# A change to a kernel

A Trainium2 kernel in raw Bass. Each change is traced through the code before it is run; then its result is given, and at the end why.

## The inputs

From the reference program:

~~~python
kernel_name = 'mk_seq_postln_d2_jaxref_r8_d6b08e'
~~~

The reference program's inputs, by name, type and shape:

~~~text
L0_attn_embedding: float32 [4, 1024, 128]
L0_attn_Wq: float32 [128, 128]
L0_attn_bq: float32 [128]
L0_attn_Wk: float32 [128, 128]
L0_attn_bk: float32 [128]
L0_attn_Wv: float32 [128, 128]
L0_attn_bv: float32 [128]
L0_attn_Wo: float32 [128, 128]
L0_attn_bo: float32 [128]
L0_ffn_wqkv: float32 [2, 128, 1536]
L0_ffn_q_scale: float32 [2, 64]
L0_ffn_k_scale: float32 [2, 64]
L0_ffn_wo: float32 [2, 512, 128]
L0_ffn_ln_g: float32 [2, 128]
L0_ffn_ln_b: float32 [2, 128]
L0_ffn_w1: float32 [2, 128, 682]
L0_ffn_b1: float32 [2, 682]
L0_ffn_w2: float32 [2, 341, 128]
L0_ffn_b2: float32 [2, 128]
L1_attn_ln_w: float32 [128]
L1_attn_ln_b: float32 [128]
L1_attn_w_q: float32 [128, 128]
L1_attn_w_kv: float32 [128, 256]
L1_attn_w_o: float32 [128, 128]
L1_attn_theta: float32 []
L1_ffn_w_gate: int32 [384, 128]
L1_ffn_w_up: int32 [384, 128]
L1_ffn_w_down: int32 [128, 384]
~~~

## The kernel

This version passes the check below. Parts that the changes do not touch are left out, as marked.

~~~python
from contextlib import ExitStack
import numpy as np
import concourse.bass as bass
from concourse import mybir
ACT = mybir.ActivationFunctionType
ALU = mybir.AluOpType
AX = mybir.AxisListType
F32 = mybir.dt.float32
BF16 = mybir.dt.bfloat16
I32 = mybir.dt.int32
P = 128
B = 4
S = 1024
D = 128
T = B * S
TILES = T // P
CH = 512
CT = CH // P
H = 16
HD = D // H
VW = 32
# ... lines 22 to 24 left out
WH = 8
WD = 64
INNER = WH * WD
WINDOW = 64
KEYS = WINDOW + P
PAIRS = WH // 2
HALF = WH // 2
HIDDEN = 341
HW = HD + 1
SQ2 = HD * HD
QUADS = HD * (HD + 1) // 2
# ... lines 36 to 41 left out
    def __init__(self, eng, sem, per, i, passed=None):
        self.eng, self.sem, self.per, self.i, self.n, self.passed = eng, sem, per, i, 0, passed
# ... lines 44 to 53 left out
class Scope:
# ... lines 55 to 59 left out
    def ps(self, name, shape, dt=F32):
        return self.ctx.enter_context(self.nc.psum_tensor(f"{self.tag}_{name}", shape, dt))
    def sem(self, name):
        handle = self.nc.alloc_semaphore(name=f"{self.tag}_{name}")
        if not self.handles:
            self.signals.callback(self.clear)
        self.handles.append(handle)
        return handle
# ... lines 68 to 80 left out
        for sem in self.sems:
            eng.wait_ge(sem, self.count)
class Kept:
    LOADS = 8 + 2 * (5 + 14) + 5 + 3
    def __init__(self, nc, ctx, early):
        s = Scope(nc, ctx, "kept")
        self.nc = nc
        self.ident_in, self.arrived, self.ready = s.sem("ident_in"), s.sem("arrived"), s.sem("ready")
        self.ident = s.sb("ident", [P, P])
        self.wqkv = s.sb("wqkv", [P, 3 * D])
        self.wo = s.sb("wo", [P, D])
        self.gain, self.bias = s.sb("gain", [P, 1]), s.sb("bias", [P, 1])
        self.raw = s.sb("raw", [P, 3, 3 * P], I32)
# ... lines 94 to 101 left out
        self.pos = s.sb("pos", [P, S // P])
        self.basef = s.sb("basef", [P, HD // 2])
        self.hi16 = s.sb("hi16", [P, 1], BF16)
        self.ang = s.sb("ang", [P, 4, S // P, HD // 2])
        self.trig = s.sb("trig", [P, 2, S // P, HD // 2])
        self.rt = s.sb("rt", [P, 4, S // P, HD])
        self.rope = s.sb("rope", [P, 2, S])
        self.wswap = s.sb("wswap", [P, D])
# ... lines 110 to 115 left out
        self.token_rows = s.sb("token_rows", [P, TILES, D])
        self.mixer_in = {"N": s.sb("N", [P, 2, CT, D]), "HT": s.sb("HT", [P, 2, CH]), "mhalf": s.sb("mhalf", [P, CT]),
# ... lines 118 to 123 left out
        self.wo0 = s.sb("wo0", [P, D])
        self.bo0 = s.sb("bo0", [P, D])
        self.local = [{"wqkv": s.sb(f"wqkv{n}", [P, 3 * INNER]), "wo": s.sb(f"lwo{n}", [P, PAIRS, D]),
                       "scales": s.sb(f"scales{n}", [P, 2, WD]), "tab": s.sb(f"tab{n}", [P, 4, S // P, WD])} for n in range(2)]
        self.ffn = [{"wg": s.sb(f"wg{n}", [P, HIDDEN]), "wu": s.sb(f"wu{n}", [P, HIDDEN]), "wd": s.sb(f"wd{n}", [P, 3, D]),
                     "own": s.sb(f"own{n}", [P, 8]), "b2r": s.sb(f"b2r{n}", [P, D])} for n in range(2)]
        self.rows = s.sb("rows", [P, 2, S // P, H, HD])
    def load_ident(self, eng, a):
        eng.dma_start(self.ident[:, :], a["ident"]).then_inc(self.ident_in, 16)
    def load(self, eng, a, share):
        def bring(dst, src):
            eng.dma_start(dst, src).then_inc(self.arrived, 16)
        if share == 0:
# ... lines 137 to 143 left out
            for layer in range(2):
                k = self.local[layer]
                bring(k["wqkv"][:, :], a["L0_ffn_wqkv"][layer])
# ... lines 147 to 172 left out
    def prepare_tables(self, pool, layer):
        pool.wait_ge(self.arrived, 16 * self.LOADS)
        nc, half_d, k = self.nc, WD // 2, self.local[layer]
        for z in range(2):
            cos, sin = k["tab"][:, 2 * z, :, :], k["tab"][:, 2 * z + 1, :, :]
            g = k["scales"][:, z, :].rearrange("p (a d) -> p a d", a=1)
            nc.gpsimd.tensor_tensor(cos, cos, g.broadcast_to([P, S // P, WD]), ALU.mult).then_inc(self.ready, 1)
# ... lines 180 to 245 left out
    def spread_rows(self, pool):
        pool.wait_ge(self.rope_ready, 8)
        for z in range(2):
            one = self.rt[:, z].rearrange("p t (a d) -> p t a d", a=1)
            self.nc.gpsimd.tensor_copy(self.rows[:, z], one.broadcast_to([P, S // P, H, HD])).then_inc(self.spread, 1)
# ... lines 251 to 321 left out
    def prepare_casts(self, pool):
# ... lines 323 to 327 left out
        for e in range(2):
            nc.gpsimd.tensor_copy(self.wswap[:, e:D:2], self.wqkv[:, 1 - e:D:2]).then_inc(self.ready, 1)
# ... lines 330 to 338 left out
        last = nc.vector.bn_stats(stats[:, t, :], x[:, t, :])
# ... lines 340 to 342 left out
        last = nc.vector.bn_aggr(mv[:, t, :], stats[:, t, :])
    st.then_wait(last)
    return nc.vector.tensor_scalar(veps[:, :], mv[:, :, 1], EPS, None, ALU.add)
def phase_l0_project(nc, s, kept, a, x, wq, bq, wk, bk, wv, bv, q_parts, k_parts, v_all, zero_rows, zeros_d, operands):
# ... lines 347 to 350 left out
    with s.ctx:
        ident, bvr = kept.ident, kept.mixer_in["N"][:, 0, 0, :]
        w = {n: s.sb("w" + n, [P, D]) for n in "qkv"}
        bias = {n: s.sb("b" + n, [P, 1]) for n in "qk"}
        bqs = s.sb("bqs", [P, 1])
        X = s.sb("X", [P, 2, CT, D])
        XT = s.sb("XT", [P, 2, CH])
        F = {n: s.sb("f" + n, [P, 2, CH]) for n in "qk"}
        R = s.sb("R", [P, CH])
        PT = {n: s.sb("pt" + n, [P, 2, 3, CH], BF16) for n in "qk"}
        pT = [s.ps(f"pT{j}", [P, CH]) for j in range(2)]
        pM = {n: [s.ps(f"p{n}{j}", [P, CH]) for j in range(2)] for n in "qkv"}
        qk_in, v_in = s.sem("qk_in"), s.sem("v_in")
        zeroed = s.sem("zeroed")
        bias_scaled = s.sem("bias_scaled")
        cleared = s.sem("cleared")
        first_in, batch_in = s.sem("first_in"), s.sem("batch_in")
# ... lines 368 to 370 left out
        made = {n: s.sem("made" + n) for n in "qkv"}
        taken = {n: s.sem("taken" + n) for n in "qkv"}
# ... lines 373 to 375 left out
        with nc.Block() as block:
            RUNS = [(0, 3), (3, 2), (5, 1)]
            def keys_of(eng, b, signal, cols=slice(0, S)):
                for part, (band, n) in enumerate(RUNS):
                    first = GROUP_ROWS * (b // GB) + band * HD
                    of_head = k_parts[part:part + 1, 0:HD, b * S + cols.start:b * S + cols.stop]
# ... lines 382 to 442 left out
            def _(pe):
# ... lines 444 to 450 left out
                def project(c):
                    pe.wait_ge(xt_ready, c + 1)
                    for n in "qk":
                        if c > 1:
                            pe.wait_ge(taken[n], c - 1)
                        nc.tensor.matmul(pM[n][c % 2][:, :], w[n][:, :], XT[:, c % 2, :], start=True, stop=True).then_inc(made[n], 1)
# ... lines 457 to 473 left out
            def _(act):
# ... lines 475 to 478 left out
                def take_turned(c):
# ... lines 480 to 482 left out
                    nc.scalar.copy(XT[:, c % 2, :], pT[c % 2][:, :]).then_inc(xt_ready, 1)
# ... lines 484 to 540 left out
class ProjectTail:
# ... lines 542 to 545 left out
        self.nc, self.kept, self.attn, self.landing, self.following = nc, kept, attn, landing, following
# ... lines 547 to 549 left out
        self.room, self.AT = kept.mixer_in, kept.mixer_in["HT"]
        self.pX, self.pY = pX, [None] * self.HALF + [pS[y // 2][:, y % 2, :] for y in range(4)]
# ... lines 552 to 555 left out
    def banks(self, slot):
        for i in range(self.HALF):
            self.pY[i] = self.pX[slot][:, :]
        return [self.pX[(slot + 1) % 3], self.pX[(slot + 2) % 3]]
# ... lines 560 to 599 left out
    def take(self, eng, copy, i, pT):
        eng.wait_ge(self.turned, i + 1)
        if i > 1:
            eng.wait_ge(self.made, i - 1)
        copy(self.AT[:, i % 2, :], pT[i % 2][:, :]).then_inc(self.at_ready, 1)
# ... lines 605 to 618 left out
    def add(self, dve, i):
# ... lines 620 to 622 left out
        self.nc.vector.tensor_tensor(x, self.pY[i].rearrange("p (t d) -> p t d", t=CT), x, ALU.add).then_inc(self.added, 1)
# ... lines 624 to 687 left out
def phase_l0_heads(nc, s, ended, kept, a, q_parts, k_parts, v_all, attn, operands, x_out_d, landing, following):
    UNITS = 2 * H
    NT = S // P
    HQ = S // 2
# ... lines 692 to 694 left out
    RING = 3
# ... lines 696 to 701 left out
    with s.ctx:
        ident = kept.ident
        Q, K, V = operands
        E = [s.sb(f"E{j}", [P, B, HQ]) for j in range(SLOTS)]
# ... lines 706 to 710 left out
        O = s.sb("O", [P, HQ])
        OS = s.sb("OS", [P, HQ])
        inv = s.sb("inv", [P, QT, B])
        last_inv = s.sb("last_inv", [P, QT, B])
        ones = s.sb("ones", [P, 1])
        minus = s.sb("minus", [P, 1])
        pS = [s.ps(f"pS{j}", [P, 2, HQ]) for j in range(2)]
        pX = [s.ps(f"pX{j}", [P, S // 2]) for j in range(RING)]
        pO = s.ps("pO", [P, HQ])
        loaded = s.sems("loaded", R)
        v_ready = s.sems("v_ready", R)
        scored = s.sems("scored")
        exped = s.sems("exped")
        summed = s.sems("summed", SLOTS)
# ... lines 725 to 752 left out
        class Banks:
            def __init__(self):
                self.at, self.last = 0, ["top"] * RING
            def take(self, kind="top"):
                slot, held = self.at % RING, self.last[-RING]
                back = RING - 1 - sum(k != "top" for k in self.last[len(self.last) - RING:])
                self.at += 1
                self.last.append(kind)
                return slot, held, back
# ... lines 762 to 767 left out
        with nc.Block() as block:
# ... lines 769 to 820 left out
            def _(pool):
# ... lines 822 to 832 left out
                nc.gpsimd.memset(ones[:, :], 1.0).then_inc(constants, 1)
# ... lines 834 to 878 left out
            def _(pe):
                banks = Banks()
# ... lines 881 to 977 left out
                pT = tail.banks(banks.at % RING)
# ... lines 979 to 988 left out
            def _(act):
                banks = Banks()
                kept.sines(act)
                load(act, 1, 1, K, k_parts, 1)
                def take_sums(n):
                    act.wait_ge(summed[LAST], (NT // SLOTS) * (n.n + 1))
                    act.wait_ge(o_turned, n.n)
                    nc.scalar.copy(O[:, :], pO[:, :]).then_inc(o_ready, 1)
                def take_neg(m):
# ... lines 998 to 1001 left out
                    nc.scalar.copy(negp[m.z][:, :], pX[slot][0:MAX_ROWS * ROWS, 0:P]).then_inc(neg_split[m.z], 1)
                def take_out(n):
# ... lines 1004 to 1006 left out
                    nc.scalar.copy(OS[:, :], pX[slot][:, :]).then_inc(o_taken, 1)
# ... lines 1008 to 1010 left out
                def unit(n, before, after, after2):
                    for g in range(NT):
                        act.wait_ge(summed[g % SLOTS], (NT // SLOTS) * n.n + g // SLOTS)
                        for k in range(2):
                            act.wait_ge(scored[k], NT * n.n + g + 1)
                            nc.scalar.activation(E[g % SLOTS][:, 2 * k:2 * k + 2, :], pS[k][:, :, :], ACT.Exp).then_inc(exped[k], 1)
# ... lines 1017 to 1032 left out
                pT = tail.banks(banks.at % RING)
# ... lines 1034 to 1036 left out
            def _(dve):
                banks = Banks()
                def top(m, q):
                    if q == 0:
                        dve.wait_ge(folded[m.z], m.h)
                    for k in range(2):
                        slot, _, _ = banks.take()
                        dve.wait_ge(crossed, TOPS * m.n + 2 * q + k + 1)
                        nc.vector.tensor_reduce(top2[m.z][:, ROW_ORDER[q], k:k + 1], pX[slot][:, :], AX.X, ALU.max).then_inc(topped, 1)
# ... lines 1046 to 1084 left out
class LocalStart:
    def __init__(self, nc, s, kept, x_pad):
        self.nc, self.kept, self.x_pad = nc, kept, x_pad
        tiles = kept.rows[:, :, :, :, :].rearrange("p z t h d -> p z t (h d)")
        self.Hs, self.HT, self.Y = tiles[:, 0, 0:4, :], tiles[:, 1, 0:3, :], tiles[:, 1, 4:6, :]
        self.h_in = s.sems("h_in", 4)
        self.turned, self.ht_ready = s.sem("turned"), s.sem("ht_ready")
# ... lines 1092 to 1099 left out
    def take(self, act, bank):
        act.wait_ge(self.turned, 1)
        self.nc.scalar.copy(self.HT[:, 0, :], bank[:, 0:P]).then_inc(self.ht_ready, 1)
# ... lines 1103 to 1108 left out
class FfnFeed:
    def __init__(self, nc, room, s, mids, first_rows, weights):
        self.nc, self.mids, self.first_rows, self.weights = nc, mids, first_rows, weights
        self.room = {n: room.sb(n, shape) for n, shape in (
            ("H", [P, 2, CT, D]), ("X0", [P, 2, CT, D]), ("X1", [P, 2, CT, D]), ("HT", [P, 2, CH]), ("mhalf", [P, CT]),
            ("stats", [P, CT, 6]), ("mv", [P, 2, 2, CT, 2]), ("veps", [P, 2, 2, CT]), ("rstd", [P, 2, 2, CT]))}
        self.h_in, self.x_in = s.sems("h_in_f"), s.sems("x_in_f")
        self.mhalf_set, self.in_step, self.stats_passed = s.sem("mhalf_set_f"), s.sem("in_step"), s.sem("stats_passed")
        self.var_in, self.rstd_in, self.h_normed, self.turned, self.ht_ready = (
            s.sem(n) for n in ("var_in", "rstd_in", "h_normed", "turned_f", "ht_ready_f"))
# ... lines 1119 to 1136 left out
    def load_x(self, sp, n):
        layer, nn = n // self.CHUNKS, n % self.CHUNKS
        for r, x in enumerate(self.residuals(layer)):
            sp.dma_start(self.room[f"X{r}"][:, n % 2], self.rows(x, nn)).then_inc(self.x_in[n % 2], 16)
    def halves(self, pool):
        self.nc.gpsimd.memset(self.room["mhalf"][:, :], -0.5).then_inc(self.mhalf_set, 1)
# ... lines 1143 to 1171 left out
def phase_layers(nc, tensors, signals, kept, start, arrived, feed, pad, into_mixer, ended):
    NT = S // P
    RING = 4
# ... lines 1175 to 1177 left out
    KT = -(-HIDDEN // P)
# ... lines 1179 to 1182 left out
    X = s.sb("X", [P, 2, D])
    Hs, HT, Y = start.Hs, start.HT, start.Y
# ... lines 1185 to 1188 left out
    C = s.sb("C", [P, 2, 2, INNER])
    N = s.sb("N", [P, 2, 2, INNER])
    V = s.sb("V", [P, 2, INNER])
    VA = s.sb("VA", [P, 2, INNER])
    QT = s.sb("QT", [P, PAIRS, P])
    KTT = s.sb("KT", [P, PAIRS, 2, 2, WINDOW])
    nb = s.sb("nb", [P, 2, WH])
    tot, rec = (s.sb(n, [P, WH]) for n in ("tot", "rec"))
    E = s.sb("E", [P, 2, PAIRS, P])
    ET = s.sb("ET", [P, 2, PAIRS, P])
    OT = s.sb("OT", [P, PAIRS, P])
    G = [s.sb(f"G{k}", [P, CH]) for k in range(KT)]
    U = [s.sb(f"U{k}", [P, 2, CH]) for k in range(KT)]
    FY = s.sb("FY", [P, 2, CT, D])
    stats = s.sb("stats", [P, CT, 6])
    mv = s.sb("mv", [P, 2, CT, 2])
    veps, rstd, shift = (s.sb(n, [P, 2, CT]) for n in ("veps", "rstd", "shift"))
    pS = [s.ps(f"pS{u}", [P, 2, PAIRS, P]) for u in range(2)]
    pQK = s.ps("pQK", [P, 2, INNER])
    pV = s.ps("pV", [P, INNER])
    pO = s.ps("pO", [P, PAIRS, P])
    banks = [[pS[u][:, z, :, :].rearrange("p a c -> p (a c)") for z in range(2)] for u in range(2)] + [[pQK[:, z, :] for z in range(2)]]
    pY = pO[:, :, :].rearrange("p a c -> p (a c)")
    token_rows = kept.token_rows[:, :, :].rearrange("p (c t) d -> p c t d", t=CT)
    s = signals
    mhalf_set = s.sem("mhalf_set")
    cleared, least_set = s.sem("cleared"), s.sem("least_set")
    h_in, turned, ht_ready = start.h_in, start.turned, start.ht_ready
    x_in, stored = s.sems("x_in"), s.sems("stored")
    v_low, v_high = s.sems("v_low"), s.sems("v_high")
    (qk_made, v_made, v_ready, squared, summed, clamped, inv_ready, spun,
     added, rotated, qk_turned, q_ready, k_ready, scored, biased, weighed, ot_ready, y_made, y_ready) = (
        s.sem(n) for n in "qk_made v_made v_ready squared summed clamped inv_ready spun "
        "added rotated qk_turned q_ready k_ready scored biased weighed ot_ready y_made y_ready".split())
# ... lines 1223 to 1225 left out
        s.sem(n) for n in ("down_made", "down_taken", "var_out", "rstd_out", "shift_out", "done"))
# ... lines 1227 to 1238 left out
    class Chunk:
# ... lines 1240 to 1244 left out
        def pair(self, k):
# ... lines 1246 to 1258 left out
        before = [(m, j) for m in range(n, -1, -1) for j in range(KT - 1, -1, -1) if (m, j) < (n, k) and CHUNK[m].pair(j) == p]
# ... lines 1260 to 1263 left out
    def run(layer, n, *ops):
        for op, offset, *rest in ops:
            if 0 <= n + offset < TILES:
                op(Tile(TILES * layer + n + offset), *rest)
# ... lines 1268 to 1271 left out
    with nc.Block() as block:
        @block.sync
        def _(sp):
# ... lines 1275 to 1290 left out
            def keep_low(t):
                sp.wait_ge(v_ready, t.k + 1)
                reach(sp, weighed, t.k - 1)
                sp.dma_start(VA[0:WINDOW, t.u, :], V[0:WINDOW, t.u, :]).then_inc(v_low[t.u], 16)
            def keep_high(t):
                if t.k + 1 < ALL:
                    sp.wait_ge(v_ready, t.k + 1)
                    reach(sp, weighed, t.k)
                    sp.dma_start(VA[WINDOW:P, 1 - t.u, :], V[WINDOW:P, t.u, :]).then_inc(v_high[1 - t.u], 16)
# ... lines 1300 to 1305 left out
            def store_x(n):
                sp.wait_ge(down_taken, n + 1)
                sp.dma_start(feed.rows(pad["l0"][:, 1:1 + S, :], n), token_rows[:, n]).then_inc(x_stored[n % 2], 16)
# ... lines 1309 to 1349 left out
        def _(pe):
            def turn(t):
                if t.k == 0:
                    return
                pe.wait_ge(h_in[t.ring], 32 * (t.per(RING) + 1))
                reach(pe, ht_ready, t.k)
                if t.kk == 0:
                    n, k = [(m, j) for m in range(CHUNKS) for j in range(KT) if CHUNK[m].pair(j) == 2][-1]
                    pe.wait_ge(hid_ready, KT * n + k + 1)
                    dst = pQK[:, 0, 0:P]
                elif t.kk < 3:
                    if t.layer:
                        pe.wait_ge(feed.ht_ready, CHUNKS * t.layer)
# ... lines 1363 to 1369 left out
            def qk(t):
                pe.wait_ge(ht_ready, t.k + 1)
# ... lines 1372 to 1375 left out
            def v(t):
                reach(pe, v_ready, t.k)
                if t.kk == 0:
                    pe.wait_ge(ht_ready, t.k + 3)
                nc.tensor.matmul(pV[:, :], HT[:, t.turn, :], t.wqkv[:, 2 * INNER:3 * INNER], start=True, stop=True).then_inc(v_made, 1)
# ... lines 1381 to 1388 left out
            def score(t):
                if t.k == 0:
                    pe.wait_ge(cleared, 2)
                pe.wait_ge(q_ready, t.k + 1)
# ... lines 1393 to 1414 left out
            def weigh(t):
                for r in range(2):
                    pe.wait_ge(et_ready[r], t.k + 1)
                pe.wait_ge(ht_ready, min(t.k + 5, TILES * (t.layer + 1)))
# ... lines 1419 to 1446 left out
            def up(n, k):
                m, p, before = CHUNK[n], CHUNK[n].pair(k), last_use(n, k)
                tiles = TILES * (m.layer + 1)
                pe.wait_ge(feed.ht_ready, n + 1)
                if before:
                    pe.wait_ge(hid_ready, KT * before[0] + before[1] + 1)
# ... lines 1453 to 1458 left out
                nc.tensor.matmul(banks[p][0][0:rows, :], m.wg[:, k * P:k * P + rows], feed.room["HT"][:, m.u, :], start=True, stop=True)
                nc.tensor.matmul(banks[p][1][0:rows, :], m.wu[:, k * P:k * P + rows], feed.room["HT"][:, m.u, :], start=True, stop=True)\
                    .then_inc(made, 1)
            def down(n):
                m = CHUNK[n]
                pe.wait_ge(hid_ready, KT * (n + 1))
# ... lines 1465 to 1494 left out
            def forward(layer):
# ... lines 1496 to 1515 left out
                if following:
                    run(layer + 1, -2, (turn, 3))
                up(n + 1, 1)
                down(n)
                if following:
                    run(layer + 1, -1, (qk, 2))
                up(n + 1, 2)
                if following:
                    run(layer + 1, -1, (turn, 3), (v, 1))
                down(n + 1)
            for layer in range(LAYERS):
# ... lines 1527 to 1532 stand in the diff
                if t.k == 0:
# ... lines 1534 to 1537 left out
                src = pQK[:, 0, 0:P] if t.kk == 0 else pV[:, t.kk * P:(t.kk + 1) * P] if t.kk < 3 else pO[:, 1, :]
                nc.scalar.copy(HT[:, t.turn, :], src).then_inc(ht_ready, 1)
            def square(t):
                act.wait_ge(qk_made, t.k + 1)
                reach(act, summed, t.k)
                nc.scalar.activation(SQ[:, :, :], pQK[:, :, :], ACT.Square).then_inc(squared, 1)
            def take_q(t):
                act.wait_ge(qk_turned, t.k + 1)
                reach(act, scored, t.k)
                nc.scalar.copy(QT[:, :, :], pS[t.u][:, 0, :, :]).then_inc(q_ready, 1)
            def take_k(t):
                act.wait_ge(qk_turned, t.k + 1)
                reach(act, scored, t.k)
                nc.scalar.copy(KTT[:, :, :, t.u, :], pS[t.u][:, 1, :, :].rearrange("p a (w c) -> p a w c", w=2)).then_inc(k_ready, 1)
            def take_o(t):
                act.wait_ge(weighed, t.k + 1)
                reach(act, y_made, t.k)
                nc.scalar.copy(OT[:, :, :], pO[:, :, :]).then_inc(ot_ready, 1)
# ... lines 1556 to 1563 left out
            def take_et(t, r):
                act.wait_ge(e_turned[r], t.k + 1)
                reach(act, weighed, t.k)
                nc.scalar.copy(ET[:, r, :, :], pS[t.u][:, r, :, :]).then_inc(et_ready[r], 1)
            def gate(n, k):
                m = CHUNK[n]
                act.wait_ge(made, KT * n + k + 1)
                reach(act, hid_ready, KT * (n - 1) + k + 1 if n else 0)
                rows = width[k]
                nc.scalar.activation(G[k][0:rows, :], banks[m.pair(k)][0][0:rows, :], ACT.Gelu, bias=m.own[0:rows, k:k + 1]).then_inc(gated, 1)
# ... lines 1574 to 1595 left out
            def forward(layer):
# ... lines 1597 to 1613 left out
                if following:
                    run(layer + 1, -3, (square, 3))
                gate(n + 1, 0)
                if following:
                    run(layer + 1, -3, (take_h, 4))
# ... lines 1619 to 1621 left out
                if following:
                    run(layer + 1, -2, (square, 3))
                gate(n + 1, 2)
                if following:
                    run(layer + 1, -2, (take_h, 4))
# ... lines 1627 to 1638 stand in the diff
            nc.gpsimd.memset(VA[:, 0, :], 0.0).then_inc(cleared, 1)
            nc.gpsimd.memset(sums[:, :, 1], 1e-24).then_inc(least_set, 1)
# ... lines 1641 to 1663 left out
            def power_out(n):
# ... lines 1665 to 1667 left out
                nc.gpsimd.tensor_tensor(rstd[:, m.u], veps[:, m.u], feed.room["mhalf"][:, :], ALU.pow).then_inc(rstd_out, 1)
# ... lines 1669 to 1696 left out
        def _(dve):
# ... lines 1698 to 1719 left out
            def take_v(t):
# ... lines 1721 to 1724 left out
                nc.vector.tensor_copy(V[:, t.u, :], pV[:, :]).then_inc(v_ready, 1)
# ... lines 1726 to 1739 left out
            def add_x(t):
# ... lines 1741 to 1743 left out
                nc.vector.tensor_tensor(Y[:, t.u, :], pO[:, 0, :], X[:, t.u, :], ALU.add).then_inc(y_ready, 1)
            def feed_take(n):
# ... lines 1746 to 1748 left out
                nc.vector.tensor_scalar(feed.room["HT"][:, m.u, :], m.turned_in(), m.own[:, 2 * KT:2 * KT + 1], m.own[:, 2 * KT + 1:2 * KT + 2],
                                        ALU.mult, ALU.add).then_inc(feed.ht_ready, 1)
            def hidden(n, k):
                m, rows = CHUNK[n], width[k]
                dve.wait_ge(gated, KT * n + k + 1)
# ... lines 1754 to 1756 left out
            def add_rows(n):
# ... lines 1758 to 1763 left out
                nc.vector.tensor_tensor(dst, pY.rearrange("p (t d) -> p t d", t=CT), feed.room["X0"][:, m.u], ALU.add).then_inc(down_taken, 1)
# ... lines 1765 to 1853 left out
class IntStart:
    def __init__(self, nc, s, sems, kept, hidden):
        self.nc, self.kept, self.hidden, self.KT = nc, kept, hidden, hidden // P
        self.weights = {"wg": s.sb("wg", [P, hidden]), "wu": s.sb("wu", [P, hidden]), "wd": s.sb("wd", [P, self.KT, D])}
        self.room = {"HT": s.sb("HT", [P, 2, CH])}
        self.rows = kept.token_rows[:, :, :].rearrange("p (c t) d -> p c t d", t=CT)
        self.weights_turned, self.weights_ready, self.turned, self.ht_ready = (
            sems.sem(n) for n in ("weights_turned", "weights_ready", "turned", "ht_ready"))
# ... lines 1862 to 1866 left out
    def take_weights(self, dve, banks):
        w = self.weights
        for z, dst in enumerate((w["wg"][:, :], w["wu"][:, :], w["wd"][:, :, :].rearrange("p t d -> p (t d)"))):
            dve.wait_ge(self.weights_turned, z + 1)
            self.nc.vector.tensor_copy(dst, banks[z][:, 0:self.hidden]).then_inc(self.weights_ready, 1)
    def turn(self, pe, bank, ident, n=0):
        if n > 0:
            pe.wait_ge(self.ht_ready, n)
# ... lines 1875 to 1877 left out
    def take(self, dve, bank, n=0):
        dve.wait_ge(self.turned, n + 1)
        self.nc.vector.tensor_copy(self.room["HT"][:, n % 2, :], bank).then_inc(self.ht_ready, 1)
def phase_ffn(nc, s, start, ended, kept, weights, c, gate, hidden, ln, norm_out, by_act, x_out_d=None, arrived=None, landing=None, following=None):
    KT = -(-hidden // P)
    width = [min(P, hidden - k * P) for k in range(KT)]
    CHUNKS = T // CH
    with s.ctx:
# ... lines 1886 to 1888 left out
        HT = start.room["HT"]
        token_rows = kept.token_rows[:, :, :].rearrange("p (c t) d -> p c t d", t=CT)
        G = [s.sb(f"G{k}", [P, CH]) for k in range(KT)]
        U = [s.sb(f"U{k}", [P, 2, CH]) for k in range(KT)]
        Y = s.sb("Y", [P, 2, CT, D])
        halves = s.sb("halves", [P, CT])
        stats = s.sb("stats", [P, CT, 6])
        mv = s.sb("mv", [P, 2, CT, 2])
        veps, rstd, shift = (s.sb(n, [P, 2, CT]) for n in ("veps", "rstd", "shift"))
        pT = s.ps("pT", [P, CH])
        pG = [s.ps(f"pG{k}", [P, CH]) for k in range(KT)]
        pU = [s.ps(f"pU{k}", [P, CH]) for k in range(KT)]
        pY = s.ps("pY", [P, CH])
        turned, ht_ready = start.turned, start.ht_ready
        made, gated, hid_ready = (s.sems(n, KT) for n in ("made", "gated", "hid_ready"))
        y_made, y_taken, var_out, rstd_out, shift_out, done = (
            s.sem(n) for n in ("y_made", "y_taken", "var_out", "rstd_out", "shift_out", "done"))
        out_step, out_passed, x_summed, halves_set = (s.sem(n) for n in ("out_step", "out_passed", "x_summed", "halves_set"))
# ... lines 1907 to 1909 left out
        if ln:
            TERMS = [lambda u, r=r: start.room[f"X{r}"][:, u] for r in range(1, len(start.residuals))]
            TERMS.append(lambda u: start.b2r[:, :].rearrange("p (t d) -> p t d", t=1).broadcast_to([P, CT, D]))
        def residual(n):
            return start.room["X0"][:, n % 2] if ln else token_rows[:, n]
        with nc.Block() as block:
# ... lines 1916 to 1969 left out
            def _(pe):
                if not ln:
                    pe.wait_ge(start.weights_ready, 3)
                def step(n):
# ... lines 1974 to 1982 left out
                    if live(n):
                        pe.wait_ge(ht_ready, n + 1)
# ... lines 1985 to 2003 left out
            def _(act):
                def gate_of(n, k):
# ... lines 2006 to 2009 left out
                    nc.scalar.activation(G[k][0:m, :], pG[k][0:m, :], gate, bias=bias, scale=c).then_inc(gated[k], 1)
# ... lines 2011 to 2080 left out
class MixerStart:
    def __init__(self, nc, s, kept):
# ... lines 2083 to 2088 stand in the diff
        r = self.room
        if c == 0:
# ... lines 2091 to 2096 left out
    def take_stats(self, dve, c):
        r = self.room
# ... lines 2099 to 2109 left out
    def norm(self, act, c):
        r, u = self.room, c % 2
# ... lines 2112 to 2118 left out
    def turn(self, pe, bank, c=0):
        pe.wait_ge(self.h_normed, c + 1)
        if c > 0:
            pe.wait_ge(self.ht_ready, c)
# ... lines 2123 to 2128 stand in the diff
    def gpsimd(self, pool, n):
        if n in (5, 6):
# ... lines 2131 to 2140 left out
def phase_l1_attention(nc, s, kept, start, following, ended):
    NT = S // P
    QUARTER = HD // 2
    FORMS = QUADS + HD + 1
    PH = H // 2
    CHUNKS = 2 * B
    UP = [0, 4, 2, 6, 1, 5, 3, 7]
    with s.ctx:
        ident, wqkv, wo = kept.ident, kept.wqkv, kept.wo
        X, room = start.rows, start.room
        HT, mhalf, stats, mv, veps, rstd, shift = (room[n] for n in ("HT", "mhalf", "stats", "mv", "veps", "rstd", "shift"))
        CQ, SQ, QR = (s.sb(n, [P, 2, CH]) for n in ("CQ", "SQ", "QR"))
        CK, SK = (s.sb(n, [P, 2, CT, D]) for n in ("CK", "SK"))
        VA = s.sb("VA", [P, 2, NT, PH, VW])
        FK = s.sb("FK", [P, 2, NT, H, FORMS])
        FT = s.sb("FT", [P, 2, PH, CH])
        ZT = s.sb("ZT", [P, 2, P])
        ZC = s.sb("ZC", [P, 2 * P])
        Z2 = s.sb("Z2", [P, PH, VW])
        OT = s.sb("OT", [P, 2, CH])
        rec = s.sb("rec", [P, 2, CT, PH])
        A = s.sb("A", [P, 2, CT, D])
        AT = s.sb("AT", [P, 2, CH])
        Y = s.sb("Y", [P, 2, CT, D])
        pT = s.ps("pT", [P, CH])
        pM = [s.ps(f"pM{z}", [P, CH]) for z in range(2)]
# ... lines 2167 to 2175 stand in the diff
        o_made, o_turned, rec_ready, a_ready, a_turned, at_ready, y_made, y_taken = (
            s.sem(n) for n in ("o_made", "o_turned", "rec_ready", "a_ready", "a_turned", "at_ready", "y_made", "y_taken"))
# ... lines 2178 to 2187 left out
        def run(b, *ops):
            for op, j, offset, *rest in ops:
                if 0 <= b + offset < B:
                    op(Chunk(b + offset, j), *rest)
# ... lines 2192 to 2211 stand in the diff
                    nc.gpsimd.tensor_tensor(QR[:, m.u], CQ[:, m.u], SQ[:, m.u], ALU.add).then_inc(q_ready, 1)
                def add_k(m):
                    pool.wait_ge(k_spun, m.c + 1)
                    reach(pool, z_made, 2 * (m.b - 1))
                    lin = FK[:, m.b % 2, m.tiles, :, QUADS:QUADS + HD].rearrange("p t h d -> p (t h) d")
                    nc.gpsimd.tensor_tensor(lin, CK[:, m.u].rearrange("p t (h d) -> p (t h) d", h=H),
                                            SK[:, m.u].rearrange("p t (h d) -> p (t h) d", h=H), ALU.add).then_inc(k_added, 1)
                def square_k(m):
                    pool.wait_ge(k_added, m.c + 1)
                    f = FK[:, m.b % 2, m.tiles, :, :].rearrange("p t h d -> p (t h) d")
# ... lines 2222 to 2229 left out
                                                k[:, :, 4 * z + 2:4 * z + 4].rearrange("p n (a x) -> p n a x", a=1).broadcast_to([P, n, 2, 2]),
                                                ALU.mult)
# ... lines 2232 to 2237 stand in the diff
                    step(b)
                ended.release()
            @block.tensor
            def _(pe):
                def turn_h(m):
                    reach(pe, y_taken, 2 * (m.b - 1))
# ... lines 2244 to 2249 stand in the diff
                    reach(pe, a_ready, 2 * (m.c - 2))
                    for z, w in enumerate((wqkv[:, 0:D], kept.wswap[:, :])):
                        last = nc.tensor.matmul(pM[z][:, :], w, HT[:, m.u, :], start=True, stop=True)
                    last.then_inc(q_made, 1)
                def make_kv(m):
                    pe.wait_ge(ht_ready, m.c + 1)
                    reach(pe, k_spun, m.c)
                    reach(pe, v_taken, m.c)
                    for z, bank in ((1, pK), (2, pV)):
                        for t in range(CT):
                            last = nc.tensor.matmul(bank[:, t * P:(t + 1) * P], HT[:, m.u, t * P:(t + 1) * P], wqkv[:, z * D:(z + 1) * D],
                                                    start=True, stop=True)
                    last.then_inc(kv_made, 1)
                def form(m, n):
                    if n == 0:
                        pe.wait_ge(q_ready, m.c + 1)
                    reach(pe, ft_ready, PH * m.c + n - 1)
                    quarter, par = UP[n] // 2, UP[n] % 2
                    rows = slice(64 * (quarter // 2), 64 * (quarter // 2) + 64)
# ... lines 2269 to 2275 stand in the diff
                        reach(pe, z_ready, m.b)
                    for t in range(m.j * CT, (m.j + 1) * CT):
                        for g in range(2):
                            for c in range(4):
                                a = 4 * g + c
                                last = nc.tensor.matmul(pZ[VW * c:VW * c + VW, 2 * FORMS * g:2 * FORMS * (g + 1)], VA[:, m.b % 2, t, a, :],
                                                        FK[:, m.b % 2, t, 2 * a:2 * a + 2, :].rearrange("p h f -> p (h f)"),
                                                        start=(t == 0 and g == 0), stop=(t == NT - 1), skip_group_check=True)
                    last.then_inc(z_made, 1)
                def turn_z(m):
                    pe.wait_ge(zt_ready, m.b + 1)
                    for g in range(2):
                        last = nc.tensor.transpose(pZ[:, 2 * P + g * P:2 * P + (g + 1) * P], ZT[:, g, :], ident[:, :])
                    last.then_inc(z_turned, 1)
                def mix_z(m):
                    pe.wait_ge(zc_ready, m.b + 1)
                    nc.tensor.matmul(pZ[:, 0:2 * P], kept.mixer[:, :], ZC[:, :], start=True, stop=True).then_inc(z_mixed, 1)
                def read_out(m, g):
                    pe.wait_ge(ft_ready, PH * (m.c + 1))
# ... lines 2295 to 2331 left out
                pe.wait_ge(ft_ready, PH * CHUNKS)
# ... lines 2333 to 2336 left out
                following.turn(pe, pV, ident)
            @block.scalar
            def _(act):
# ... lines 2340 to 2347 left out
                def take_h(m):
                    reach(act, kv_made, m.c - 1)
                    reach(act, q_made, m.c - 1)
# ... lines 2351 to 2358 stand in the diff
                    nc.scalar.copy(v, pV[:, :].rearrange("p (n r d) -> p n r d", r=2, d=HD)).then_inc(v_taken, 1)
                def take_form(m, n):
                    act.wait_ge(formed, PH * m.c + n + 1)
                    if n == 0:
# ... lines 2363 to 2368 stand in the diff
                def take_zt(m):
                    act.wait_ge(z_turned, m.b + 1)
                    reach(act, z_mixed, m.b)
                    nc.scalar.copy(ZC[:, :], pZ[:, 2 * P:4 * P]).then_inc(zc_ready, 1)
                def take_out(m, g):
                    act.wait_ge(o_made, 2 * m.c + g + 1)
                    reach(act, o_turned, 2 * (m.c - 1) + g + 1)
                    nc.scalar.copy(OT[:, g, :], pM[0][:, :]).then_inc(ot_ready[g], 1)
                def take_a(m):
                    act.wait_ge(a_turned, m.c + 1)
                    reach(act, y_made, m.c - 1)
                    nc.scalar.copy(AT[:, m.u, :], pT[:, :]).then_inc(at_ready, 1)
                def step(b):
                    run(b, (take_h, 0, 1), (take_out, 0, 0, 0), (take_v, 0, 1), (take_h, 1, 1), (take_out, 0, 0, 1), (take_form, 0, 1, 0),
# ... lines 2383 to 2390 left out
            def _(dve):
                def stats_in(m):
# ... lines 2393 to 2399 left out
                def spin_q(m):
                    dve.wait_ge(q_made, m.c + 1)
                    reach(dve, q_ready, m.c - 1)
                    cols = slice(m.j * CH, (m.j + 1) * CH)
                    nc.vector.tensor_tensor(CQ[:, m.u], pM[0][:, :], kept.rope[:, 0, cols], ALU.mult)
                    nc.vector.tensor_tensor(SQ[:, m.u], pM[1][:, :], kept.rope[:, 1, cols], ALU.mult).then_inc(q_spun, 1)
                def spin_k(m):
                    dve.wait_ge(kv_made, m.c + 1)
                    reach(dve, k_added, m.c - 1)
                    src = pK[:, :].rearrange("p (t h d) -> p t h d", t=CT, h=H)
# ... lines 2410 to 2413 left out
                    for e in range(2):
                        last = nc.vector.tensor_tensor(sin[:, :, :, e:HD:2], src[:, :, :, 1 - e:HD:2], table(3, slice(e, HD, 2), QUARTER), ALU.mult)
# ... lines 2416 to 2422 stand in the diff
                    nc.vector.tensor_tensor(Z2[:, :, 0:2 * HW].rearrange("p a (r c) -> p a r c", r=2),
                                            pZ[:, 0:2 * P].rearrange("p (a c) -> p a c", a=PH)[:, :, 0:2 * HW].rearrange("p a (r c) -> p a r c", r=2),
                                            sees, ALU.mult).then_inc(z_ready, 1)
                def divide(m, g):
                    dve.wait_ge(o_turned, 2 * m.c + g + 1)
                    reach(dve, a_turned, m.c - 1)
                    o = pM[1][:, :].rearrange("p (t a c) -> p t a c", t=CT, c=VW)[:, :, :, 0:2 * HW].rearrange("p t a (r c) -> p t a r c", r=2)
# ... lines 2430 to 2432 left out
                    nc.vector.tensor_tensor(A[:, m.u, :, g * D // 2:(g + 1) * D // 2].rearrange("p t (a r d) -> p t a r d", r=2, d=HD),
# ... lines 2434 to 2436 left out
                def add_x(m):
                    dve.wait_ge(y_made, m.c + 1)
                    reach(dve, done, m.c - 1)
                    nc.vector.tensor_tensor(Y[:, m.u], pT[:, :].rearrange("p (t d) -> p t d", t=CT), X[:, m.c], ALU.add).then_inc(y_taken, 1)
                def shift_in_by(m):
                    start.shift_by(dve, m.c)
                def shift_out_by(m):
                    dve.wait_ge(rstd_out, m.c + 1)
                    reach(dve, done, m.c - 1)
# ... lines 2446 to 2451 stand in the diff
                        (shift_out_by, 1, 0), (take_mixed, 0, 1))
                for b in range(-1, B):
                    step(b)
                following.take_weights(dve, (pF[0], pF[1], pK))
                following.take(dve, pV[:, :])
def build(nc, a, out):
# ... lines 2458 to 2461 left out
    pad = {n: scratch(n, [B, 1 + S, D]) for n in ("xa", "m0", "l0", "m1")}
    tokens = {n: v[:, 1:1 + S, :] for n, v in pad.items()}
    with ExitStack() as ctx:
        early = ctx.enter_context(ExitStack())
        kept = Kept(nc, ctx, early)
# ... lines 2467 to 2486 left out
        with ExitStack() as rooms:
            room = Scope(nc, rooms, "w")
            feed = FfnFeed(nc, Scope(nc, rooms, "f"), layers, [pad["m0"], pad["m1"]], tokens["xa"], kept.ffn)
            into_mixer = MixerStart(nc, mixer, kept)
# ... lines 2491 to 2541 left out
~~~

## The check

Each version is built for the chip and then run in the instruction-level simulator with its race detector on. The run must end, and the outputs must be finite and agree with the reference within bounds. A version can fail by a data race, a semaphore race, a deadlock, NaN or inf, wrong values, a read of memory that it has not written, or a refusal by the build. The simulator fills memory that was never written with NaN and refuses most reads of bytes that still belong to an earlier tile.

## Change 1, to the kernel above

~~~diff
--- before.py
+++ after.py
@@ -1527,6 +1527,7 @@
                 attention(layer)
                 forward(layer)
             into_mixer.turn(pe, banks[2][0])
+            into_mixer.first_queries(pe, (banks[0][1], banks[1][0]))
         @block.scalar
         def _(act):
             def take_h(t):
@@ -1627,12 +1628,12 @@
                 if ends:
                     into_mixer.scalar(act, CHUNKS - 1)
                     norm(n)
+                    into_mixer.take(act, banks[2][0])
                     into_mixer.scalar(act, CHUNKS)
                     norm(n + 1)
             for layer in range(LAYERS):
                 attention(layer)
                 forward(layer)
-            into_mixer.take(act, banks[2][0])
         @block.gpsimd
         def _(pool):
             nc.gpsimd.memset(KTT[:, :, 1, 1, :], 0.0).then_inc(cleared, 1)
@@ -2083,6 +2084,7 @@
         self.nc, self.kept, self.room = nc, kept, kept.mixer_in
         self.rows = kept.token_rows[:, :, :].rearrange("p (c t) d -> p c t d", t=CT)
         self.halves_set, self.in_step, self.stats_passed = s.sem("halves_set"), s.sem("in_step"), s.sem("stats_passed")
+        self.q_made = s.sem("q_made")
         self.var_in, self.rstd_in, self.shift_in, self.h_normed, self.turned, self.ht_ready = (
             s.sem(n) for n in ("var_in", "rstd_in", "shift_in", "h_normed", "turned", "ht_ready"))
     def power(self, pool, c):
@@ -2123,6 +2125,11 @@
         for t in range(CT):
             last = self.nc.tensor.transpose(bank[:, t * P:(t + 1) * P], self.room["N"][:, c % 2, t, :], self.kept.ident[:, :])
         last.then_inc(self.turned, 1)
+    def first_queries(self, pe, banks):
+        pe.wait_ge(self.ht_ready, 1)
+        for z, w in enumerate((self.kept.wqkv[:, 0:D], self.kept.wswap[:, :])):
+            last = self.nc.tensor.matmul(banks[z][:, :], w, self.room["HT"][:, 0, :], start=True, stop=True)
+        last.then_inc(self.q_made, 1)
     def take(self, act, bank, c=0):
         act.wait_ge(self.turned, c + 1)
         self.nc.scalar.activation(self.room["HT"][:, c % 2, :], bank[:, :], ACT.Identity, bias=self.kept.bias[:, :], scale=self.kept.gain[:, :])            .then_inc(self.ht_ready, 1)
@@ -2167,9 +2174,10 @@
         pK, pV = s.ps("pK", [P, CH]), s.ps("pV", [P, CH])
         pF = [s.ps(f"pF{z}", [P, CH]) for z in range(2)]
         pZ = s.ps("pZ", [P, CH])
-        set_up = s.sem("set_up")
+        set_up, values_clear, values_set = s.sem("set_up"), s.sem("values_clear"), s.sem("values_set")
         ht_ready = start.ht_ready
-        q_made, q_spun, q_ready, formed, ft_ready = (s.sem(n) for n in ("q_made", "q_spun", "q_ready", "formed", "ft_ready"))
+        q_made = start.q_made
+        q_spun, q_ready, formed, ft_ready = (s.sem(n) for n in ("q_spun", "q_ready", "formed", "ft_ready"))
         kv_made, v_taken, k_spun, k_added, fk_ready = (s.sem(n) for n in ("kv_made", "v_taken", "k_spun", "k_added", "fk_ready"))
         z_made, zt_ready, z_turned, zc_ready, z_mixed, z_ready = (
             s.sem(n) for n in ("z_made", "zt_ready", "z_turned", "zc_ready", "z_mixed", "z_ready"))
@@ -2192,20 +2200,24 @@
         with nc.Block() as block:
             @block.gpsimd
             def _(pool):
-                nc.gpsimd.memset(ZT[:, :, :], 0.0).then_inc(set_up, 1)
-                nc.gpsimd.memset(Z2[:, :, :], 0.0).then_inc(set_up, 1)
-                nc.gpsimd.memset(VA[:, :, :, :, :], 0.0).then_inc(set_up, 1)
-                nc.gpsimd.memset(FK[:, :, :, :, FORMS - 1:FORMS], 1.0).then_inc(set_up, 1)
-                pool.wait_ge(set_up, 4)
-                for u in range(2):
+                def ready_values(u):
+                    nc.gpsimd.memset(VA[:, u], 0.0).then_inc(values_clear, 1)
+                    pool.wait_ge(values_clear, u + 1)
                     ones = VA[:, u, :, :, 0:2 * HW].rearrange("p t a (r c) -> p (t a) r c", r=2)[:, :, :, HD:HW]
-                    nc.gpsimd.memset(ones, 1.0).then_inc(set_up, 1)
+                    nc.gpsimd.memset(ones, 1.0).then_inc(values_set, 1)
+                def ready_rest():
+                    nc.gpsimd.memset(ZT[:, :, :], 0.0).then_inc(set_up, 1)
+                    nc.gpsimd.memset(Z2[:, :, :], 0.0).then_inc(set_up, 1)
+                    ready_values(1)
+                ready_values(0)
                 def power_in(m):
                     start.power(pool, m.c)
                 def power_out(m):
                     reach(pool, done, m.c - 1)
                     pool.wait_ge(var_out, m.c + 1)
                     nc.gpsimd.tensor_tensor(rstd[:, 1, m.u], veps[:, 1, m.u], mhalf[:, :], ALU.pow).then_inc(rstd_out, 1)
+                def ready_keys():
+                    nc.gpsimd.memset(FK[:, :, :, :, FORMS - 1:FORMS], 1.0).then_inc(set_up, 1)
                 def add_q(m):
                     pool.wait_ge(q_spun, m.c + 1)
                     reach(pool, formed, PH * (m.c - 1))
@@ -2232,6 +2244,12 @@
                     nc.gpsimd.tensor_tensor(f[:, :, 24:28], k[:, :, 0:HD:2], k[:, :, 1:HD:2], ALU.mult)
                     nc.gpsimd.tensor_tensor(f[:, :, 28:36], k, k, ALU.mult).then_inc(fk_ready, 1)
                 def step(b):
+                    if b < 0:
+                        run(b, (add_q, 0, 1), (power_in, 0, 2))
+                        ready_keys()
+                        run(b, (add_k, 0, 1), (square_k, 0, 1), (add_q, 1, 1), (power_in, 1, 2), (add_k, 1, 1), (square_k, 1, 1))
+                        ready_rest()
+                        return
                     run(b, (power_in, 0, 2), (add_q, 0, 1), (add_k, 0, 1), (square_k, 0, 1), (add_q, 1, 1), (power_in, 1, 2), (add_k, 1, 1),
                         (square_k, 1, 1), (power_out, 0, 0), (power_out, 1, 0))
                 for b in range(-1, B):
@@ -2244,6 +2262,8 @@
                     if m.c > 0:
                         start.turn(pe, pT, m.c)
                 def make_q(m):
+                    if m.c == 0:
+                        return
                     pe.wait_ge(ht_ready, m.c + 1)
                     reach(pe, q_spun, m.c)
                     reach(pe, ot_ready[1], m.c - 2)
@@ -2269,7 +2289,7 @@
                     nc.tensor.matmul(pF[n % 2][:, :], kept.forms[rows, quarter % 2, par, :], QR[rows, m.u, :], start=True, stop=True).then_inc(formed, 1)
                 def gather(m):
                     if m.c == 0:
-                        pe.wait_ge(set_up, 6)
+                        pe.wait_ge(set_up, 1)
                     pe.wait_ge(fk_ready, m.c + 1)
                     pe.wait_ge(v_taken, m.c + 1)
                     if m.j == 0:
@@ -2351,8 +2371,8 @@
                     if m.c > 0:
                         start.take(act, pT, m.c)
                 def take_v(m):
-                    if m.c == 0:
-                        act.wait_ge(set_up, 6)
+                    if m.j == 0 and m.b < 2:
+                        act.wait_ge(values_set, m.b + 1)
                     act.wait_ge(kv_made, m.c + 1)
                     reach(act, z_made, 2 * (m.b - 1))
                     v = VA[:, m.b % 2, m.tiles, :, 0:2 * HW].rearrange("p t a (r c) -> p (t a) r c", r=2)[:, :, :, 0:HD]
@@ -2363,6 +2383,8 @@
                         reach(act, o_made, 2 * (m.c - 1))
                     nc.scalar.activation(FT[:, m.u, UP[n], :], pF[n % 2][:, :], ACT.Square, bias=kept.mixed[:, 20:21]).then_inc(ft_ready, 1)
                 def take_z(m):
+                    if m.b == 0:
+                        act.wait_ge(set_up, 3)
                     act.wait_ge(z_made, 2 * (m.b + 1))
                     reach(act, z_turned, m.b)
                     nc.scalar.copy(ZT[:, :, 0:2 * FORMS], pZ[:, 0:4 * FORMS].rearrange("p (g f) -> p g f", g=2)).then_inc(zt_ready, 1)
@@ -2416,7 +2438,7 @@
                     last.then_inc(k_spun, 1)
                 def take_mixed(m):
                     if m.b == 0:
-                        dve.wait_ge(set_up, 6)
+                        dve.wait_ge(set_up, 3)
                     dve.wait_ge(z_mixed, m.b + 1)
                     reach(dve, o_made, 4 * m.b)
                     sees = kept.mixed[:, 18:20].rearrange("p (a r c) -> p a r c", a=1, c=1).broadcast_to([P, PH, 2, HW])
@@ -2446,6 +2468,10 @@
                     nc.vector.scalar_tensor_tensor(shift[:, 1, m.u], mv[:, 1, m.u, :, 0], -1.0, rstd[:, 1, m.u], ALU.mult, ALU.mult)\
                         .then_inc(shift_out, 1)
                 def step(b):
+                    if b < 0:
+                        run(b, (spin_q, 0, 1), (spin_k, 0, 1), (stats_in, 0, 2), (stats_in, 1, 2), (shift_in_by, 0, 2), (spin_q, 1, 1),
+                            (spin_k, 1, 1), (shift_in_by, 1, 2), (take_mixed, 0, 1))
+                        return
                     run(b, (stats_in, 0, 2), (spin_q, 0, 1), (spin_k, 0, 1), (stats_in, 1, 2), (divide, 0, 0, 0), (divide, 0, 0, 1),
                         (shift_in_by, 0, 2), (spin_q, 1, 1), (spin_k, 1, 1), (divide, 1, 0, 0), (add_x, 0, 0), (shift_in_by, 1, 2),
                         (divide, 1, 0, 1), (stats_out, 0, 0), (add_x, 1, 0), (shift_out_by, 0, 0), (stats_out, 1, 0),
~~~

### Trace

1. Hunks in order.
- PE, end of layers: `first_queries` after `turn`, into `banks[0][1]` and `banks[1][0]`.
- ACT: `into_mixer.take` moves from after the layer loop to between `norm(n)` and `scalar(act, CHUNKS)`.
- `MixerStart`: new semaphore `q_made`; new method, two matmuls and one increment.
- L1 semaphores: `values_clear` and `values_set` are new; `q_made` comes from `start`.
- L1 pool: the VA memsets are split by `u`; FK's ones move to `ready_keys`, ZT, Z2 and VA[:,1] to `ready_rest`; step(-1) gets its own order.
- PE: `make_q(0)` returns; `gather` waits `set_up` 1.
- ACT: `take_v` waits `values_set`, `take_z` waits `set_up` 3.
- DVE: `take_mixed` waits `set_up` 3; step(-1) gets its own order.

2. Where do the early matmuls land? In the layers phase `pS[0]` holds two banks of [PAIRS=4 × 128] fp32 = 2 KiB, `pS[1]` two, `pQK` two, `pV` one, `pO` one: 0-1, 2-3, 4-5, 6, 7. So `banks[0][1]` is bank 1 and `banks[1][0]` bank 2. L1 allocates `pT` 0, `pM[0]` 1, `pM[1]` 2, `pK` 3, `pV` 4, `pF` 5-6, `pZ` 7. With allocation in order from an empty PSUM, z=0 meets `pM[0]` and z=1 meets `pM[1]`, the pair that `spin_q` reads. Both phases fill all 8 banks, which leaves no other start for the sequence.

3. Are banks 1 and 2 free then? The last PE work is `down(n + 1)`, which waits `hid_ready` for all KT*(n+2) pieces; `hidden` waits `gated`. So every ACT gate read and DVE up read of the last chunk has finished, and earlier users precede. `down` itself writes `pY` = `pO`, bank 7, and `turn` writes bank 4. Each matmul has `start=True` and 512 fp32 columns, one bank. Legal and unshared.

4. Operands: `w` is [128,128] and HT[:,0,:] is [128,512], as in the removed trip of `make_q`. HT is `kept.mixer_in["HT"]`, which outlives both phases; its write is ordered by `pe.wait_ge(self.ht_ready, 1)`. `wswap` is written by pool in `prepare_casts`; the call site is left out. If it ran in an earlier block, the block boundary orders it; the printed lines do not decide more.

5. Does the moved `take` deadlock? ACT waits `turned` 1; PE's `turn` waits `h_normed` 1 after `down(n + 1)`. That down needs the last gates, and `gate(n + 1, 2)` is earlier on ACT. It needs DVE `hidden` and `add_rows` for the previous chunk, whose output normalisation `norm(n)` also precedes `take`. Only `norm(n + 1)` is behind it, and nothing on PE's remaining list consumes that. `h_normed` 1 must come from `scalar(act, CHUNKS - 1)`; the body of `scalar` is left out. Two calls, and two chunks pre-normalised before L1 (`turn_h` for c=1 waits `h_normed` 2), fit chunk 0 in the first call and chunk 1 in the second.

6. L1 with `q_made` already 1: DVE `spin_q(0)` waits 1 and reads banks 1 and 2, ordered after PE's matmuls by that increment. `make_q(1)` waits `q_spun` 1 and brings `q_made` to 2; chunk c still meets c+1. The dropped waits of trip 0 were `ht_ready` 1, repeated by `make_kv(0)`, and `reach` targets of zero or less. Bank 4, read by the moved `take`, is first rewritten as `pV` by `make_kv(0)`, after `ht_ready` 1.

7. Does the handoff under a new tensor name count as an unwritten read? The bytes and their written bits are the ones TensorE wrote; raw PSUM tensors are address ranges, and PSUM contents persist by the Trainium skill's PSUM page. No printed line clears PSUM at a phase change. This remains the least familiar part.

8. Pool counts. `ready_values(0)`: `values_clear` 1, own wait 1, ones, `values_set` 1. In step(-1): FK's memset makes `set_up` 1, then ZT 2, Z2 3, then VA[:,1]: `values_clear` 2, wait 2, `values_set` 2. The explicit wait stands between the zero fill and the ones, so the cores of the Pool engine cannot overtake one another there. FK column 44 is disjoint from `add_k`'s 36:44 and `square_k`'s 0:36.

9. Readers. `gather(0)` waits `set_up` 1 (FK ones, both halves) and `v_taken` 1. `take_v` at b=0 waits `values_set` 1 and at b=1 waits 2; gather for either slot is ordered through `v_taken`. b=2 reuses slot 0 with its ones intact. Could `set_up` 1 be met by ZT's memset instead of FK's? Between them pool executes `add_k(0)` through `square_k(1)`; `add_q(1)` waits `q_spun` 2, and `gather(0)` also needs `fk_ready` 1. Increments come from one strict FIFO queue, as the skill's PSUM page says of GpSimd. ZT: `take_z(0)` waits 3, covering 2. Z2: `take_mixed(0)` waits 3. Later batches follow on the same engines. Two old totals of 6 therefore become 3 plus `values_set` 2: the same six events.

10. Deadlock in step(-1)? Pool: add_q(0) needs `q_spun` 1 (DVE's first op); power_in(2) needs stats_in(2), DVE's third op, after spin_k(0), which needs only `kv_made` 1. PE gives that from `ht_ready` 1. add_k(0) needs `k_spun` 1, done. DVE shift_in_by(2) needs power_in(2), which is behind add_q(0) only. DVE spin_q(1) needs `make_q(1)`: `ht_ready` 2, `q_spun` 1; `h_normed` 2 comes from the layers phase. Its `reach(q_ready, 0)` is empty. Pool add_q(1) then passes, power_in(3) follows stats_in(3), and shift_in_by(3) follows that. take_mixed(0) needs `ready_rest`, which only waits pool's own clears. ACT `take_z(0)` waits for the same. No cycle in the printed order; ACT's full step(-1) list is partly left out.

11. Does DVE's early return lose an operation? At b=-1 the ops of offset 0 are skipped by `run` anyway. Offsets 1 and 2 on the printed list are stats_in twice, spin_q and spin_k twice, shift_in_by twice and take_mixed: all present. Pool's offset-0 power_out is skipped likewise. With only stats_in(2) moved on DVE, `stats` and `mv` keep one order of chunks.

12. The riskiest new access is DVE's read of `pM` banks written in the previous phase; matching bank order and `dve.wait_ge(q_made, m.c + 1)` close it. Remaining doubt lies in `scalar`'s body and the place of `prepare_casts`. Nothing printed fails, so a pass is expected.

Verdict before the run: it passes the check (chance of passing: 82 in 100).

### Result

The version read memory that it had not written, or went out of bounds.

~~~text
RuntimeError: Attempt to read data for psum tensor la_pM0 (id: 21) accessed memory that's potentially conflicting with
  - w_pS0 (line 61, 
~~~

## Trying a fix

The message, cut after `w_pS0 (line 61, `, refuses a read through PSUM tensor `la_pM0` (id 21) of bytes still belonging to `w_pS0`. The added call `into_mixer.first_queries(pe, (banks[0][1], banks[1][0]))` writes the products through `pS[0]` and `pS[1]` of the layers phase. `make_q(0)` now returns, so nothing writes `pM` before `spin_q(0)`, which reads `pM[0][:, :]` from bank 1 after `q_made` 1. Equal addresses and a semaphore do not change the bytes' owner; `pM[1]` over `pS[1]` has the same slip. A repair must write both banks through the tensors that are read. Calling `first_queries` with `pM` at the head of the L1 tensor block does so. Reading through the ended phase's handles would lean on released allocations; the earlier `take` crosses in SBUF and can stay.

~~~diff
--- before.py
+++ after.py
@@ -1528,5 +1528,4 @@
                 forward(layer)
             into_mixer.turn(pe, banks[2][0])
-            into_mixer.first_queries(pe, (banks[0][1], banks[1][0]))
         @block.scalar
         def _(act):
@@ -2258,4 +2257,5 @@
             @block.tensor
             def _(pe):
+                start.first_queries(pe, pM)
                 def turn_h(m):
                     reach(pe, y_taken, 2 * (m.b - 1))
~~~

Both matmuls now write `pM[0]` and `pM[1]` before any other L1 tensor work, and their increment still gives `q_made` 1 for `spin_q(0)`; `make_q(0)` stays skipped and `make_q(1)` brings 2. `HT` chunk 0 is ready from the layers phase. No tensor or semaphore is added. The remaining risk is a fault that the refused read hid, in the new setup order, the split counts or left-out lists. The printed counts agree, so a pass is likely. Chance of passing: 87 in 100.

The patched version passed the check.

The run confirms that writing `pM` through its own tensors cures the refused read; the patched version was not run on a chip. It gives up one part of the change, making the queries in the layers block. "A repair must write both banks through the tensors that are read" is too strong: a copy into SBUF within the layers phase, with `spin_q` reading the copy, should also serve, though it was not run. That the earlier handles are released rests on left-out lines.

## Why change 1 failed

The deciding rule is printed in the check: most reads of bytes that still belong to an earlier tile are refused. Before the change, `make_q(0)` wrote chunk 0 through `pM` itself, in the phase that reads it.

On a chip, likely only the checker objects. The message shows that the tensors overlap; allocation in order gives equal banks. The skill's PSUM page says data persists even across executes, and `q_made` orders the read. Not run.

The trace in hindsight. Step 7 asked the right question and closed it wrongly: "raw PSUM tensors are address ranges, and PSUM contents persist". That is the chip's rule, put in place of the check's. "No printed line clears PSUM" was the wrong test: ownership mattered, and the check's text states it. Step 12 repeats the error, saying that matching bank order and the wait close the access.

What showed it: `s.ps` makes a new `psum_tensor` in each phase. The neighbouring handoff stays within one tensor: `into_mixer.turn` and `into_mixer.take` both use `banks[2][0]` in the same phase. The patched version likewise gives `first_queries` the `pM` that `spin_q` reads.

Step 9's "the same six events" is also miscounted: `set_up` 3, `values_set` 2 and `values_clear` 2 make seven, since the VA clear was split. Its "Two old totals of 6" is also wrong: three waits for 6 stood before, in `gather`, `take_v` and `take_mixed`. Step 5's "Only `norm(n + 1)` is behind it" omits `into_mixer.scalar(act, CHUNKS)`, which the diff also places after `take`. Nothing fails from these.

To carry over. When a change moves a write to PSUM or SBUF into an earlier phase and leaves the read in a later one, check that both go through the same allocated tensor. Equal addresses and a correct semaphore do not satisfy a simulator that refuses most reads of an earlier tile's bytes.
